# Graph network: gated edge messages, node update, normalised convolution, layer norm

A Trainium2 kernel in raw Bass, and a series of changes to it. Each change is traced through the code, then its result is given.

The first pass takes 98 groups of 1024 edges: the gpsimd queue gathers node rows, the tensor engine transposes them and runs the message matmuls, the scalar engine applies Gelu and Tanh, and the vector engine gates the messages and adds each 80-node window into `acc1`. Finished blocks of 128 nodes are updated and normalised beside the edge groups, and their rows go to `x1s_table` and stay in `x_nat`. The second pass takes 32 turns of three groups and one of two; in each full turn two groups use gathered rows and one is summed by dense matmuls through `ps_pair`, `dense_b` and `ps_bt`. Once the sums of a part of one or two blocks are complete, `block2` copies them to `agg_t` on the scalar engine, multiplies them into `ps_bn` on the tensor engine and normalises them on the vector engine. Every engine runs its own instruction stream, and counted semaphores such as `s_hot_d`, `s_cells`, `s_win3`, `s_acc2` and `s_fin` order them.

## The inputs

The reference program's inputs, by name, type and shape:

~~~text
x: float32 [6250, 96]
src: int32 [100000]
dst: int32 [100000]
edge_attr_32: float32 [100000, 32]
edge_weight: float32 [100000]
L0_gnn_mW1: float32 [128, 96]
L0_gnn_mb1: float32 [96]
L0_gnn_mW2: float32 [96, 96]
L0_gnn_mb2: float32 [96]
L0_gnn_gW1: float32 [128, 96]
L0_gnn_gb1: float32 [96]
L0_gnn_gW2: float32 [96, 1]
L0_gnn_gb2: float32 [1]
L0_gnn_uW1: float32 [192, 96]
L0_gnn_ub1: float32 [96]
L0_gnn_uW2: float32 [96, 96]
L0_gnn_ub2: float32 [96]
L0_gnn_ln_g: float32 [96]
L0_gnn_ln_b: float32 [96]
L1_gnn_W: float32 [96, 96]
L1_gnn_b: float32 [96]
~~~

## The kernel

This version passes the check below. Parts that the changes do not touch are left out, as marked.

~~~python
import concourse.bass as bass
from concourse import mybir
from contextlib import ExitStack
P = 128
N, E = 6250, 100000
ND, ED = 96, 32
TG = 8
GE = TG * P
TURNS = -(-E // (2 * GE))
NG = 2 * TURNS
NT = NG * TG
NB = -(-N // P)
NP = NB * P
W = 80
NW = -(-NP // W)
AW = NP + 2 * W
VC = ND + 2
HC = 2 * ND
SLOTS = 8
ROUNDS = NG // SLOTS
LEFT = NG % SLOTS
LAG = 2
LAST = 4
REST = NT - -(-E // P)
SQUASH_AFTER = (0, 3)
WD = 12
HH = -(-NB // 2)
HW = HH * WD
TW = TG * WD
TURN = 3
NTURN = NG // TURN
MIXED = NTURN * TURN
DENSE = list(range(0, MIXED, TURN))
GATHERED = [g for g in range(NG) if g not in DENSE]
DT = NTURN * TG
WCH = 26
EPS = 1e-5
ROOT_SEED = float(0x5F3759DF)
def second_pass():
    turns = [[TURN * q + 1, TURN * q + 2, TURN * q] for q in range(NTURN)] + [list(range(MIXED, NG))]
    order = [g for turn in turns for g in turn]
    place = {g: n for n, g in enumerate(order)}
    added = {g: q for q, turn in enumerate(turns) for g in turn}
    parts = []
    for b in [0] + list(range(1, NB, 2)):
        n = 1 if b == 0 else 2
        needs = range(min(2 * (b + n - 1) + 3, NG))
        parts.append((b, n, max(added[g] for g in needs), max(place[g] for g in needs) + 1))
    return turns, place, parts
TURNS2, PLACE, PARTS = second_pass()
assert ND + ED == P and NB == TURNS and SLOTS % 2 == 0 and LEFT == 2
def gnn_kernel(nc, t, out):
    fp32, i32, bf16 = mybir.dt.float32, mybir.dt.int32, mybir.dt.bfloat16
    ALU = mybir.AluOpType
    ACT = mybir.ActivationFunctionType
    AX = mybir.AxisListType.X
    ds = bass.ds
    x1s_table = nc.dram_tensor("x1s_table", [NP, ND], fp32, kind="Internal").ap()
    ctx = ExitStack()
    with ctx:
        def sb(name, shape, dt=fp32):
            return ctx.enter_context(nc.sbuf_tensor(name, shape, dt))
        def sem(name):
            return ctx.enter_context(nc.semaphore(name))
# ... lines 65 to 154 left out
        def psum(name):
            return ctx.enter_context(nc.psum_tensor(name, [P, 512], fp32))
        def psum_pair(name):
            return ctx.enter_context(nc.psum_tensor(name, [P, 2, 512], fp32))
# ... lines 159 to 226 left out
        def at(eng, place):
            return place if isinstance(place, int) else eng.snap(place)
        def wait(eng, s, count):
            if not isinstance(count, int) or count > 0:
                eng.wait_ge(s, count)
        def run_pass(eng, step_fn, block_a=None, block_b=None, even=None, odd=None, ahead=False, end=None, close=None, finish=None, usual=None):
            def second_part(b):
                if block_b is not None:
                    block_b(b)
            def beside(g):
                lag = even if g % 2 == 0 else odd
                return None if lag is None or g // 2 < lag else g // 2 - lag
            if ahead:
                step_fn(0, 0, True, None)
                eng.wait_ge(s_steer, 1)
            first = 1 if ahead else 0
            hard = eng.value_load(steer[0:1, 3 * NG:3 * NG + 1], min_val=0, max_val=NG * NW)
            with eng.If(hard < 1):
                if usual is not None:
                    usual()
                else:
                    for g in range(first, NG):
                        step_fn(g // SLOTS, g % SLOTS, True, beside(g))
                if end is not None:
                    end()
            with eng.Else():
                for v in range(first, SLOTS):
                    step_fn(0, v, False, None)
                with eng.Fori(1, ROUNDS) as k:
                    for v in range(SLOTS):
                        step_fn(k, v, False, None)
                for v in range(LEFT):
                    step_fn(ROUNDS, v, False, None)
                if close is not None:
                    close()
                if block_a is not None:
                    block_a(0)
                    with eng.Fori(1, NB) as b:
                        block_a(b)
                        second_part(b - 1)
                    second_part(NB - 1)
                if finish is not None:
                    finish()
        def group_rows(k, v):
            last = isinstance(k, int) and SLOTS * k + v == NG - 1
            return 16 * (TG * (k + 1) - (REST if last else 0))
        def spaced(items):
            return items + [None] * (TG // 2 - len(items))
# ... lines 275 to 277 left out
        def flat(ap):
            return ap.rearrange("p a b -> p (a b)")
        WTS = [(w1[:, 0:ND], t["mW1"]), (w1[:, ND:HC], t["gW1"]),
# ... lines 281 to 293 left out
        def _(sp):
# ... lines 295 to 300 left out
            sp.dma_start(dst_i[:, :], t["dst_t"]).then_inc(s_dst, 16)
            sp.dma_start(weight[:, :], t["weight_t"]).then_inc(s_dst, 16)
            for dst, src in WTS[N_W1:]:
                sp.dma_start(dst, src).then_inc(s_wts, 16)
# ... lines 305 to 307 left out
            def end1():
                for m in range(1, LAST, 2):
                    sp.wait_ge(s_xs, NB - LAST + m + 1)
                    sp.dma_start(x1s_view[:, NB - LAST + m, :], x_nat[:, NB - LAST + m, :]).then_inc(s_xsw, 16)
                for first, n, _, _ in PARTS:
                    for m in range(n):
                        sp.wait_ge(s_y, first + m + 1)
                        sp.dma_start(out_view[:, first + m, :], y[:, m, :]).then_inc(s_out, 16)
# ... lines 316 to 320 left out
        def _(pool):
            def gathers(g, slot, table, rows_sem):
                last = g == NG - 1
                for k in range(TG - (REST if last else 0)):
                    nc.gpsimd.indirect_dma_start(
                        out=rows[slot][:, k, :], out_offset=None, in_=table,
                        in_offset=bass.IndirectOffsetOnAxis(ap=idx[:, TG * g + k:TG * g + k + 1], axis=0)).then_inc(
                            rows_sem[slot], 16)
            def const(ins):
                ins.then_inc(s_const, 1)
                return 1
            n_const = 0
            pool.wait_ge(s_idx[0], 16)
            gathers(0, 0, t["x_nat"], s_rows)
            n_const += const(nc.gpsimd.memset(ident[:, :], 0.0))
            n_const += const(nc.gpsimd.memset(ones[:, :], 1.0))
            n_const += const(nc.gpsimd.memset(ones_b[:, :], 1.0))
            n_const += const(nc.gpsimd.iota(iota_i[:, :], [[1, HW]], base=0, channel_multiplier=0))
            n_const += const(nc.gpsimd.iota(win_i[:, :], [[W, NW]], base=0, channel_multiplier=0))
            n_const += const(nc.gpsimd.iota(due_i[:, :], [[0, 1]], base=-P // 2, channel_multiplier=P // 2))
            pool.wait_ge(s_const, n_const)
            n_const += const(nc.gpsimd.affine_select(out=ident[:, :], in_=ident[:, :], compare_op=ALU.not_equal, fill=1.0,
                                                     base=0, pattern=[[-1, P]], channel_multiplier=1))
            n_const += const(nc.gpsimd.affine_select(out=before[:, :], in_=ones[:, 0:NG], compare_op=ALU.is_gt, fill=0.0,
                                                     base=0, pattern=[[1, NG]], channel_multiplier=-1))
            n_const += const(nc.gpsimd.affine_select(out=pick_w[:, :], in_=ones[:, 0:1], compare_op=ALU.is_gt, fill=0.0,
                                                     base=-ND, pattern=[[0, 1]], channel_multiplier=1))
            assert n_const == N_CONST
            for g in range(1, NG):
                if TG * g == IDX_FIRST:
                    pool.wait_ge(s_idx[1], 16)
                if g >= SLOTS:
                    pool.wait_ge(s_xt, 2 * (g - SLOTS) + 2)
                gathers(g, g % SLOTS, t["x_nat"], s_rows)
            pool.wait_ge(s_steer, 1)
            hard = pool.value_load(steer[0:1, 3 * NG:3 * NG + 1], min_val=0, max_val=NG * NW)
            pool.wait_ge(s_xt, 2 * NG)
            with pool.If(hard < 1):
                pool.wait_ge(s_xsw, 16 * NB)
                for i, g in enumerate(GATHERED):
                    if i >= SLOTS:
                        pool.wait_ge(s_acc2, PLACE[GATHERED[i - SLOTS]] + 1)
                    gathers(g, i % SLOTS, x1s_table, s_rows2)
            with pool.Else():
                pool.wait_ge(s_xsw, 16 * NB)
                for g in range(NG):
                    if g >= SLOTS:
                        pool.wait_ge(s_acc2, g - SLOTS + 1)
                    gathers(g, g % SLOTS, x1s_table, s_rows2)
        @block.tensor
        def _(pe):
            pe.wait_ge(s_const, N_CONST)
            pe.wait_ge(s_spread, 1)
            nc.tensor.matmul(ps_bn[:, 0:3 * NG + 1], ones[0:NG, :], spread[:, :], start=True, stop=True).then_inc(s_bcast, 1)
            pe.wait_ge(s_spread8, 1)
            nc.tensor.matmul(ps_bt[:, 0:DT], ones[0:NG, :], spread8[:, :], start=True, stop=True)
            nc.tensor.transpose(ps_bt[0:TW, DT:DT + NG], flat(node8[:, :, :]), ident[0:NG, 0:NG]).then_inc(s_bcast8, 1)
            def window(g, u, easy, lhs, rws, acc_sem, win_sem, far_hot_sem, far_win_sem):
                wait(pe, acc_sem, g)
                for k in range(TG):
                    mm = nc.tensor.matmul(ps_win[0:rws, 0:W], lhs[:, k, :], hot[u][:, k, :],
                                          start=(k == 0), stop=(k == TG - 1))
                mm.then_inc(win_sem, 1)
                if easy:
                    return
                more = pe.value_load(steer[0:1, ds(NG + g, 1)], min_val=0, max_val=NW - 1)
                with pe.If(more > 0):
                    done = pe.value_load(steer[0:1, ds(2 * NG + g, 1)], min_val=0, max_val=NW * NG)
                    with pe.Fori(1, more + 1) as w:
                        pe.wait_ge(far_hot_sem, done + w)
                        for k in range(TG):
                            mm = nc.tensor.matmul(ps_win[0:rws, 0:W], lhs[:, k, :], far_hot[:, k, :],
                                                  start=(k == 0), stop=(k == TG - 1))
                        mm.then_inc(far_win_sem, 1)
            def window1(g, u, easy):
                pe.wait_ge(s_vals, g + 1)
                window(g, u, easy, vals[u], VC, s_acc, s_win, s_far_hot, s_far_win)
            def transposes(k, v):
                g = SLOTS * k + v
                pe.wait_ge(s_rows[v], group_rows(k, v))
                for m in range(TG):
                    if m % 4 == 0:
                        wait(pe, s_feat, 2 * g - 1 + m // 4)
                    mm = nc.tensor.transpose(ps_xt[m // 4][0:ND, P * (m % 4):P * (m % 4 + 1)], rows[v][:, m, :], ident[:, :])
                    if m % 4 == 3:
                        mm.then_inc(s_xt, 1)
            def step1(k, v, easy, b):
                g, u = SLOTS * k + v, v % 2
                if isinstance(g, int) and g == 0:
                    transposes(0, 0)
                if not (isinstance(g, int) and g >= NG - 2):
                    transposes(k + (v + 1) // SLOTS, (v + 1) % SLOTS)
                beside = ([] if b is None else [None, lambda: block1b(b)] if u == 0 else
                          [lambda: agg(b, 1, 2 * b + 3, b - 2), None, lambda: upd_in(b, 1, *place(b)), lambda: upd_out(b, 1, place(b)[0])])
                for j, also in enumerate(spaced(beside)):
                    if j == 0:
                        if isinstance(g, int) and g == 0:
                            pe.wait_ge(s_w1, W1_LANDED)
                            pe.wait_ge(s_bias, 1)
                        pe.wait_ge(s_edge[u], 16 * (SLOTS // 2 * k + v // 2 + 1))
                    if j % 2 == 0:
                        pe.wait_ge(s_feat, 2 * g + j // 2 + 1)
                    wait(pe, s_gelu, 4 * g + j - 1)
                    nc.tensor.matmul(ps_hid[j % 2][:, 0:2 * HC], ones_b[:, :], flat(b1_split[:, :, :]), start=True, stop=False)
                    for q in range(2):
                        m = 2 * j + q
                        mm = nc.tensor.matmul(ps_hid[j % 2][:, HC * q:HC * (q + 1)], feat[u][:, P * m:P * (m + 1)], w1[:, :],
                                              start=False, stop=(q == 1))
                    mm.then_inc(s_pre, 1)
                    if also is not None:
                        also()
                    if u == 0 and j == 0 and not (isinstance(g, int) and g == 0):
                        window1(g - 2, 0, easy)
                    if isinstance(g, int) and g == NG - 2 and j == 1:
                        transposes(k, v + 1)
                if u == 0 and not (isinstance(g, int) and g == 0):
                    window1(g - 1, 1, easy)
            def place(b):
                if isinstance(b, int) and b > NB - LAST:
                    return b - (NB - LAST), NB - LAST
                return 0, b
            def agg(b, n, added, copied):
                pe.wait_ge(s_acc, added)
                if isinstance(b, int) and b == 0:
                    pe.wait_ge(s_wts, WTS_LANDED)
                    pe.wait_ge(s_nodes, 32)
                    pe.wait_ge(s_fill, 1)
                wait(pe, s_xstc, copied)
                nc.tensor.matmul(ps_bt[0:ND, 0:P * n], mw2[:, :], acc1[0:ND + 1, ds(P * b, P * n)],
                                 start=True, stop=True).then_inc(s_agg, n)
            def upd_in(b, n, slot, read):
                pe.wait_ge(s_aggc, b + n)
                nc.tensor.matmul(ps_bt[0:ND, P * n:2 * P * n], uw1x[:, :], x_t[:, ds(P * b, P * n)], start=True, stop=False)
                nc.tensor.matmul(ps_bt[0:ND, P * n:2 * P * n], uw1a[:, :], agg_t[:, 0:P * n],
                                 start=False, stop=True).then_inc(s_upre, n)
                wait(pe, s_updr, read)
                pe.wait_ge(s_wsum, b + n)
                for m in range(n):
                    nc.tensor.matmul(ps_bn[:, VC * (slot + m) + ND:VC * (slot + m) + ND + 1], wsum[ND:VC, P * m:P * (m + 1)],
                                     pick_w[ND:VC, :], start=True, stop=True)
            def upd_out(b, n, slot):
                pe.wait_ge(s_ugelu, b + n)
                for m in range(n):
                    nc.tensor.matmul(ps_bn[:, VC * (slot + m):VC * (slot + m) + ND], upd_t[:, P * m:P * (m + 1)], uw2[:, :],
                                     start=True, stop=True).then_inc(s_upd, 1)
            def block1a(b):
                agg(b, 1, NG, b - 1)
                upd_in(b, 1, 0, b)
                upd_out(b, 1, 0)
            def close1():
                window1(NG - 2, 0, False)
                window1(NG - 1, 1, False)
            def end1():
                window1(NG - 2, 0, True)
                window1(NG - 1, 1, True)
                agg(NB - 2, 2, NG, NB - LAST - 1)
                upd_in(NB - 2, 2, *place(NB - 2))
                upd_out(NB - 2, 2, place(NB - 2)[0])
                block1b(NB - LAST - 1)
                pe.wait_ge(s_xstc, NB - LAST)
                pe.wait_ge(s_xs, NB)
                for m in range(LAST):
                    nc.tensor.transpose(ps_bt[0:ND, P * m:P * (m + 1)], x_nat[:, NB - LAST + m, :], ident[:, :]).then_inc(s_xst, 1)
            def block1b(b, easy=True):
                wait(pe, s_xstc, b)
                pe.wait_ge(s_xs, b + 1)
                nc.tensor.transpose(ps_bt[0:ND, 2 * P:3 * P], x_nat[:, b, :] if easy else xs[:, :], ident[:, :]).then_inc(s_xst, 1)
            run_pass(pe, step1, block1a, lambda b: block1b(b, False), ahead=True, even=LAG + 3, odd=LAG, end=end1, close=close1)
            def step2(k, v, easy, b):
                g, u = SLOTS * k + v, v % 2
                pe.wait_ge(s_rows2[v], group_rows(k, v))
                pe.wait_ge(s_hot2, g + 1)
                window(g, u, easy, rows[v], ND, s_acc2, s_win2[u], s_far_hot2, s_far_win2)
            def block2(b, n=1):
                pe.wait_ge(s_sum2, b + n)
                wait(pe, s_finr, b)
                for m in range(n):
                    nc.tensor.matmul(ps_bn[:, VC * m:VC * m + ND], agg_t[:, P * m:P * (m + 1)], w_gcn[:, :],
                                     start=True, stop=True).then_inc(s_fin, 1)
            def dense2(d):
                for k in range(TG):
                    if k % (TG // 2) == 0:
                        pe.wait_ge(s_hot_d, 2 * d + 2 * k // TG + 1)
                    wait(pe, s_cellc, TG * d + k - 1)
                    for m in range(2):
                        mm = nc.tensor.matmul(ps_pair[k % 2][:, m, 0:HW], hot_low[:, k, :], hot_place[:, 2 * k + m, :],
                                              start=True, stop=True)
                    mm.then_inc(s_cells, 1)
                    if k == TG - 3:
                        for b, n, ready, _ in PARTS:
                            if ready == d - 1:
                                block2(b, n)
                if d == 0:
                    pe.wait_ge(s_xs, NB)
                    pe.wait_ge(s_xstc, NB)
                wait(pe, s_rowsumc, d)
                pe.wait_ge(s_cellc, TG * (d + 1))
                for c in range(NB):
                    mm = nc.tensor.matmul(ps_bt[0:TW, 0:ND], wide[:, TW * c:TW * (c + 1)],
                                          x_nat[:, c, :], start=(c == 0), stop=(c == NB - 1))
                mm.then_inc(s_rowsum, 1)
            def place_sums(d, n, col):
                pe.wait_ge(s_rowsumc, d + 1)
                pe.wait_ge(s_hot_n, d + 1)
                nc.tensor.matmul(ps_win[0:ND, W * col:W * (col + 1)], sum_rows[:, :], hot_node[:, :],
                                 start=True, stop=True).then_inc(s_win3, 1)
            def gathered_sums(i, n, col):
                pe.wait_ge(s_rows2[i % SLOTS], group_rows(i // SLOTS, i % SLOTS) - (16 * REST if i == len(GATHERED) - 1 else 0))
                pe.wait_ge(s_hot2, i + 1)
                if col == 0:
                    wait(pe, s_acc2, n)
                for k in range(TG):
                    mm = nc.tensor.matmul(ps_win[0:ND, W * col:W * (col + 1)], rows[i % SLOTS][:, k, :], hot[i % 2][:, k, :],
                                          start=(k == 0), stop=(k == TG - 1))
                mm.then_inc(s_win3, 1)
            def usual2():
                for q, turn in enumerate(TURNS2):
                    if q < NTURN:
                        dense2(q)
                    else:
                        for b, n, ready, _ in PARTS:
                            if ready == q - 1:
                                block2(b, n)
                    for col, g in enumerate(turn):
                        if g in DENSE:
                            place_sums(q, PLACE[g], col)
                        else:
                            gathered_sums(GATHERED.index(g), PLACE[g], col)
                for b, n, ready, _ in PARTS:
                    if ready == NTURN:
                        block2(b, n)
            run_pass(pe, step2, block2, usual=usual2)
        @block.scalar
        def _(act):
            def copy_rows(g, u):
                for m in range(2):
                    act.wait_ge(s_xt, 2 * g + m + 1)
                    nc.scalar.activation(feat[u][0:ND, 4 * P * m:4 * P * (m + 1)], ps_xt[m][0:ND, :], ACT.Copy).then_inc(s_feat, 1)
            def step1(k, v, easy, b):
                g, u = SLOTS * k + v, v % 2
                if isinstance(g, int) and g == 0:
                    copy_rows(0, 0)
                if not (isinstance(g, int) and g >= NG - 2):
                    copy_rows(g + 1, 1 - u)
                wait(act, s_vals, g - 1)
                beside = ([] if b is None else [None, lambda: block1b(b)] if u == 0 else
                          [lambda: copy_sums(b, 1), None, lambda: upd_gelu(b, 1)])
                for j, also in enumerate(spaced(beside)):
                    act.wait_ge(s_pre, 4 * g + j + 1)
                    nc.scalar.activation(flat(hid[u][:, 2 * j:2 * j + 2, :]), ps_hid[j % 2][:, 0:2 * HC], ACT.Gelu).then_inc(s_gelu, 1)
                    if j == (0 if isinstance(g, int) and g == NG - 1 else SQUASH_AFTER[u]) and not (isinstance(g, int) and g == 0):
                        squash1(g - 1, 1 - u)
                    if isinstance(g, int) and g == NG - 2 and j == 1:
                        copy_rows(g + 1, 1 - u)
                    if also is not None:
                        also()
                if not (isinstance(g, int) and g >= NG - 2):
                    act.dma_start(feat[u][ND:P, :], edge_view[:, ds(g + 2, 1), :].rearrange("p o c -> p (o c)")).then_inc(s_edge[u], 16)
            def squash1(g, u):
                act.wait_ge(s_logit, g + 1)
                nc.scalar.activation(squash[u][:, :], logit[u][:, :], ACT.Tanh, bias=half_gb2[:, :], scale=0.5).then_inc(s_squash, 1)
            def copy_sums(b, n):
                wait(act, s_upd, b)
                act.wait_ge(s_agg, b + n)
                nc.scalar.activation(agg_t[:, 0:P * n], ps_bt[0:ND, 0:P * n], ACT.Copy).then_inc(s_aggc, n)
                nc.scalar.activation(wsum[ND:VC, 0:P * n], acc1[ND:VC, ds(P * b, P * n)], ACT.Copy).then_inc(s_wsum, n)
            def upd_gelu(b, n):
                act.wait_ge(s_upre, b + n)
                nc.scalar.activation(upd_t[0:ND, 0:P * n], ps_bt[0:ND, P * n:2 * P * n], ACT.Gelu).then_inc(s_ugelu, n)
            def block1a(b):
                copy_sums(b, 1)
                upd_gelu(b, 1)
            def close1():
                squash1(NG - 1, 1)
            def end1():
                squash1(NG - 1, 1)
                copy_sums(NB - 2, 2)
                upd_gelu(NB - 2, 2)
                block1b(NB - LAST - 1)
                for m in range(0, LAST, 2):
                    act.wait_ge(s_xs, NB - LAST + m + 1)
                    act.dma_start(x1s_view[:, NB - LAST + m, :], x_nat[:, NB - LAST + m, :]).then_inc(s_xsw, 16)
                act.wait_ge(s_xst, NB)
                nc.scalar.activation(acc1[0:ND, P * (NB - LAST):P * NB], ps_bt[0:ND, 0:P * LAST], ACT.Copy).then_inc(s_xstc, LAST)
            def block1b(b, easy=True):
                b = at(act, b)
                act.wait_ge(s_xs, b + 1)
                act.dma_start(x1s_view[:, ds(b, 1), :], x_nat[:, ds(b, 1), :] if easy else xs[:, :].rearrange("p (o c) -> p o c", o=1)).then_inc(s_xsw, 16)
                act.wait_ge(s_xst, b + 1)
                nc.scalar.activation(acc1[0:ND, ds(P * b, P)], ps_bt[0:ND, 2 * P:3 * P], ACT.Copy).then_inc(s_xstc, 1)
            run_pass(act, step1, block1a, lambda b: block1b(b, False), ahead=True, even=LAG + 3, odd=LAG, end=end1, close=close1)
            def step2(k, v, easy, b):
                pass
            def block2(b, added, n=1):
                act.wait_ge(s_acc2, added)
                wait(act, s_fin, b)
                nc.scalar.activation(agg_t[:, 0:P * n], acc1[0:ND, ds(P * b, P * n)], ACT.Copy).then_inc(s_sum2, n)
            def block2b(b):
                b = at(act, b)
                act.wait_ge(s_y, b + 1)
                act.dma_start(out_view[:, ds(b, 1), :], y[:, 0:1, :]).then_inc(s_out, 16)
            def dense2(d):
                wait(act, s_rowsum, d)
                for k in range(TG):
                    act.wait_ge(s_cells, TG * d + k + 1)
                    nc.scalar.activation(dense_b[:, :, :, k, :], ps_pair[k % 2][:, :, 0:HW].rearrange("p h (c j) -> p h c j", j=WD), ACT.Copy).then_inc(s_cellc, 1)
                    if k == 1:
                        for b, n, ready, added in PARTS:
                            if ready == d - 1:
                                block2(b, added, n)
                act.wait_ge(s_rowsum, d + 1)
                wait(act, s_win3, TURN * d)
                nc.scalar.activation(sum_rows[:, :], ps_bt[0:TW, 0:ND], ACT.Copy).then_inc(s_rowsumc, 1)
            def usual2():
                for q in range(NTURN):
                    dense2(q)
                for b, n, ready, added in PARTS:
                    if ready >= NTURN - 1:
                        block2(b, added, n)
            run_pass(act, step2, lambda b: block2(b, NG), block2b, usual=usual2)
            act.wait_ge(s_out, 16 * NB)
        @block.vector
        def _(dve):
            nc.vector.memset(b1_split[:, :, :], 0.0)
            nc.vector.memset(rin[:, :], 1.0)
            nc.vector.memset(chosen[:, :], 0.0)
            nc.vector.memset(upd_t[ND:ND + 1, :], 1.0).then_inc(s_fill, 1)
            chain = [0]
            def link(ins):
                chain[0] += 1
                ins.then_inc(s_chain, 1)
                dve.wait_ge(s_chain, chain[0])
            by_turn = lambda a: a[:, 0:MIXED].rearrange("p (x r) -> p x r", r=TURN)[:, :, 0:1]
# ... lines 654 to 677 left out
            nc.vector.scalar_tensor_tensor(spread[:, 3 * NG:3 * NG + 1], over[:, :], is_dense[:, :], spread[:, 3 * NG:3 * NG + 1],
                                           ALU.mult, ALU.add)
            nc.vector.tensor_scalar(spread[:, 2 * NG:3 * NG], before[0:NG, :], extra[:, :], None, ALU.mult).then_inc(s_spread, 1)
            own = lambda a: a[:, 0:MIXED].rearrange("p (x r) -> p x r", r=TURN)
            nc.vector.tensor_tensor(spread8[:, :].rearrange("p (x k) -> p x k", k=TG),
# ... lines 683 to 713 left out
            def column(ap):
                return ap.rearrange("p (k o) -> p k o", o=1)
# ... lines 716 to 730 left out
            nc.vector.drain()
            nc.vector.tensor_scalar(cell[:, :, 1:2], cell[:, :, 0:1], float(-HW), None, ALU.add).then_inc(s_bcast8, 1)
            def over_window(ap):
                return ap.rearrange("p (k o) -> p k o", o=1).to_broadcast([P, TG, W])
            def one_hot(place, rel):
                return nc.vector.tensor_tensor(
                    place[:, :, :], over_window(rel),
                    places_ps[:, 0:W].rearrange("p (o w) -> p o w", o=1).to_broadcast([P, TG, W]), ALU.is_equal)
            def weigh_hot(place, g, easy):
                if easy:
                    by = weight_ps[:, TG * (g % WCH):TG * (g % WCH + 1)]
                else:
                    by = weight[:, ds(TG * g, TG)]
                return nc.vector.tensor_tensor(place[:, :, :], place[:, :, :], over_window(by), ALU.mult)
            def take_window(acc, rws, g, u, easy, win_sem, win_count, acc_sem, far_hot_sem, far_win_sem, weigh):
# ... lines 746 to 750 left out
                if easy:
                    added.then_inc(acc_sem, 1)
                    return
                more = dve.value_load(steer[0:1, ds(NG + g, 1)], min_val=0, max_val=NW - 1)
# ... lines 755 to 773 left out
            def rsqrt(n):
# ... lines 775 to 779 left out
                for _ in range(3):
# ... lines 781 to 784 left out
                    nc.vector.drain()
                    nc.vector.scalar_tensor_tensor(r, s, 1.5, r, ALU.add, ALU.mult)
                nc.vector.drain()
            def window1(g, u, easy):
                take_window(acc1, VC, g, u, easy, s_win, g + 1, s_acc, s_far_hot, s_far_win, False)
            def gate1(g, u):
                dve.wait_ge(s_squash, g + 1)
                nc.vector.tensor_scalar(gate_ps[u], squash[u][:, :], 0.5, 0.5, ALU.mult, ALU.add)
                nc.vector.drain()
                nc.vector.tensor_copy(vals[u][:, :, ND:ND + 1], column(gate_ps[u]))
                nc.vector.tensor_tensor(vals[u][:, :, 0:ND], hid[u][:, :, 0:ND],
                                        column(gate_ps[u]).to_broadcast([P, TG, ND]), ALU.mult).then_inc(s_vals, 1)
            def step1(k, v, easy, b):
                g, u = SLOTS * k + v, v % 2
                if u == 0 and not (isinstance(g, int) and g == 0):
                    gate1(g - 1, 1)
                if not (isinstance(g, int) and g < 2):
                    window1(g - 2, u, easy)
                one_hot(hot[u], dst_rel[:, ds(TG * g, TG)])
                nc.vector.tensor_tensor(vals[u][:, :, ND + 1:VC], column(weight[:, ds(TG * g, TG)]),
                                        column(places_ps[:, 0:1]).to_broadcast([P, TG, 1]), ALU.add)
                if u == 1:
                    gate1(g - 1, 0)
                if b is not None and not (isinstance(b, int) and b == NB - LAST):
                    block1a(b)
                dve.wait_ge(s_gelu, 4 * g + 4)
                nc.vector.tensor_tensor(prod[:, :, :], hid[u][:, :, ND:HC],
                                        gw2_ps.rearrange("p (o c) -> p o c", o=1).to_broadcast([P, TG, ND]), ALU.mult)
                nc.vector.drain()
                nc.vector.tensor_reduce(logit[u][:, :], prod[:, :, :], AX, ALU.add).then_inc(s_logit, 1)
            def close1(easy=False):
                gate1(NG - 1, 1)
                window1(NG - 2, 0, easy)
                window1(NG - 1, 1, easy)
            def block1(firsts, seconds, easy=True):
                row = lambda a, b: a[:, ds(b, 1), :].rearrange("p o c -> p (o c)")
                n_a, n_b = len(firsts), len(seconds)
                n = n_a + n_b
                nc.vector.drain()
                for m in range(n_b):
                    nc.vector.bn_stats(stats[:, n_a + m, :], h2[:, m, :])
                if n_a:
                    these = ds(firsts[0], n_a)
                    if isinstance(firsts[0], int) and firsts[0] == 0:
                        dve.wait_ge(s_nodes, 32)
                    dve.wait_ge(s_upd, firsts[-1] + 1)
# ... lines 831 to 835 left out
                    nc.vector.tensor_tensor(x1b[:, these, :], x_nat[:, these, :],
                                            ln_b[:, :].rearrange("p (o c) -> p o c", o=1).to_broadcast([P, n_a, ND]), ALU.add)
                nc.vector.drain()
                for m in range(n_a):
# ... lines 840 to 850 left out
                for m, b in enumerate(seconds):
                    root_b = root[:, n_a + m:n_a + m + 1]
                    if not easy:
                        wait(dve, s_xst, b)
                        wait(dve, s_xsw, 16 * b)
                    nc.vector.tensor_scalar(row(x_nat, b) if easy else xs[:, :], h2_c[:, m, :], root_b, dinv[:, ds(b, 1)], ALU.mult,
                                            ALU.mult).then_inc(s_xs, 1)
                for m, b in enumerate(seconds):
                    root_b = root[:, n_a + m:n_a + m + 1]
# ... lines 860 to 862 left out
                for m, b in enumerate(firsts):
                    nc.vector.scalar_tensor_tensor(h2[:, m, :], h_g[:, m, :], root[:, m:m + 1], row(x1b, b), ALU.mult, ALU.add)
            def block1a(b, easy=True):
                block1([b], [] if isinstance(b, int) and b == 0 else [b - 1], easy)
            def finish1():
                block1([], [NB - 1], False)
            def end1():
                close1(True)
                last = list(range(NB - LAST, NB))
                block1(last, [NB - LAST - 1])
                block1([], last)
            run_pass(dve, step1, lambda b: block1a(b, False), ahead=True, even=LAG + 1, end=end1, close=close1, finish=finish1)
            dve.wait_ge(s_xstc, NB)
            def step2(k, v, easy, b):
                g, u = SLOTS * k + v, v % 2
                one_hot(hot[u], dst_rel[:, ds(TG * g, TG)])
                nc.vector.drain()
                weigh_hot(hot[u], g, False).then_inc(s_hot2, 1)
                if not (isinstance(g, int) and g == 0):
                    take_window(acc1, ND, g - 1, 1 - u, easy, s_win2[1 - u], SLOTS // 2 * k + v // 2 + u, s_acc2, s_far_hot2, s_far_win2, True)
            def close2(easy=False):
                take_window(acc1, ND, NG - 1, 1, easy, s_win2[1], TURNS, s_acc2, s_far_hot2, s_far_win2, True)
            def dense2(d, m):
                g = DENSE[d]
                ks = range(TG // 2 * m, TG // 2 * (m + 1))
                wait(dve, s_cells, TG * (d - 1) + ks[-1] + 1)
                for k in ks:
                    nc.vector.tensor_scalar(hot_low[:, k, :], places_ps[:, 0:P], src_low[:, TG * d + k:TG * d + k + 1],
                                            weight[:, TG * g + k:TG * g + k + 1], ALU.is_equal, ALU.mult)
                cells = cell[:, TG * d + ks[0]:TG * d + ks[-1] + 1, :].rearrange("p k (h o) -> p (k h) o", o=1)
                nc.vector.tensor_tensor(hot_place[:, 2 * ks[0]:2 * ks[-1] + 2, :], cells.to_broadcast([P, TG, HW]),
                                        places_ps.rearrange("p (o w) -> p o w", o=1).to_broadcast([P, TG, HW]),
                                        ALU.is_equal).then_inc(s_hot_d, 1)
            def node2(d):
                nc.vector.tensor_scalar(hot_node[:, :], places_ps[0:TW, 0:W], node_of[:, DENSE[d]:DENSE[d] + 1], None,
                                        ALU.is_equal).then_inc(s_hot_n, 1)
            def gathered2(i, g):
                if i == 0 or g // WCH != GATHERED[i - 1] // WCH:
                    nc.vector.drain()
                    these = weight[:, TG * WCH * (g // WCH):min(NT, TG * WCH * (g // WCH + 1))]
                    nc.vector.tensor_copy(weight_ps[:, 0:these.shape[1]], these)
                one_hot(hot[i % 2], dst_rel[:, TG * g:TG * (g + 1)])
                nc.vector.drain()
                weigh_hot(hot[i % 2], g, True).then_inc(s_hot2, 1)
            def first_node(g):
                return dve.value_load(steer[0:1, g:g + 1], min_val=0, max_val=NP - 1)
            def usual2():
                for m in range(2):
                    dense2(0, m)
                for q, turn in enumerate(TURNS2):
                    if q < NTURN:
                        node2(q)
                    for g in turn:
                        if g not in DENSE:
                            gathered2(GATHERED.index(g), g)
                    for b, n, ready, _ in PARTS:
                        if ready == q - 1:
                            block2(list(range(b, b + n)))
                    if q + 1 < NTURN:
                        for m in range(2):
                            dense2(q + 1, m)
                    nodes = [first_node(g) for g in turn]
                    nc.vector.drain()
                    for col, g in enumerate(turn):
                        if col:
                            nc.vector.drain()
                        else:
                            dve.wait_ge(s_win3, PLACE[turn[-1]] + 1)
                        node = nodes[col]
                        nc.vector.tensor_tensor(acc1[0:ND, ds(node, W)], acc1[0:ND, ds(node, W)], ps_win[0:ND, W * col:W * (col + 1)],
                                                ALU.add).then_inc(s_acc2, 1)
                for b, n, ready, _ in PARTS:
                    if ready == NTURN:
                        block2(list(range(b, b + n)))
            def block2(blocks):
                n = len(blocks)
                nc.vector.drain()
                for m, b in enumerate(blocks):
                    if m == 0:
                        dve.wait_ge(s_fin, blocks[-1] + 1)
                    nc.vector.scalar_tensor_tensor(h[:, m, :], ps_bn[:, VC * m:VC * m + ND], dinv[:, ds(b, 1)],
                                                   x1b[:, ds(b, 1), :].rearrange("p o c -> p (o c)"),
                                                   ALU.mult, ALU.add).then_inc(s_finr, 1)
                nc.vector.drain()
                for m in range(n):
                    nc.vector.bn_stats(stats[:, m, :], h[:, m, :])
                nc.vector.drain()
                for m in range(n):
                    nc.vector.bn_aggr(mv[:, m, :], stats[:, m, :])
                nc.vector.drain()
                nc.vector.tensor_scalar(rin[:, 0:n].rearrange("p (k o) -> p k o", o=1), mv[:, 0:n, 1:2], EPS, None, ALU.add)
                rsqrt(n)
                wait(dve, s_out, 16 * blocks[0])
                for m in range(n):
                    nc.vector.tensor_scalar(y[:, m, :], h[:, m, :], mv[:, m, 0:1], root[:, m:m + 1], ALU.subtract,
                                            ALU.mult).then_inc(s_y, 1)
            run_pass(dve, step2, lambda b: block2([b]), close=close2, usual=usual2)
N_CONST = 9
IDX_FIRST = 2 * TG
def kernel(**inputs):
# ... lines 963 to 967 left out
    EPAD = NT * P
    def by_tile(v, fill):
        full = np.full((EPAD,), fill, v.dtype)
        full[:E] = v
        return full.reshape(NT, P).T
# ... lines 973 to 995 left out
    t = {k[3:]: nc.dram_tensor(k, v.shape, mb.dt.from_np(v.dtype), kind="ExternalInput").ap() for k, v in arrays.items()}
    out = nc.dram_tensor("out_nodes", (NP, ND), mb.dt.float32, kind="ExternalOutput").ap()
# ... lines 998 to 1001 left out
~~~

## The check

Each version is built for the chip and then run in the instruction-level simulator with its race detector on. The run must end, and the outputs must be finite and agree with the reference within bounds. A version can fail by a data race (a PSUM bank conflict among them), a semaphore race, a deadlock, NaN or inf, wrong values, a read of memory that it has not written, or a refusal by the build. The simulator fills memory that was never written with NaN and refuses most reads of bytes that still belong to an earlier tile.

## Change 1, to the kernel above

~~~diff
--- before.py
+++ after.py
@@ -506,10 +506,6 @@
                         mm = nc.tensor.matmul(ps_pair[k % 2][:, m, 0:HW], hot_low[:, k, :], hot_place[:, 2 * k + m, :],
                                               start=True, stop=True)
                     mm.then_inc(s_cells, 1)
-                    if k == TG - 3:
-                        for b, n, ready, _ in PARTS:
-                            if ready == d - 1:
-                                block2(b, n)
                 if d == 0:
                     pe.wait_ge(s_xs, NB)
                     pe.wait_ge(s_xstc, NB)
@@ -537,10 +533,9 @@
                 for q, turn in enumerate(TURNS2):
                     if q < NTURN:
                         dense2(q)
-                    else:
-                        for b, n, ready, _ in PARTS:
-                            if ready == q - 1:
-                                block2(b, n)
+                    for b, n, ready, _ in PARTS:
+                        if ready == q - 1:
+                            block2(b, n)
                     for col, g in enumerate(turn):
                         if g in DENSE:
                             place_sums(q, PLACE[g], col)
@@ -624,18 +619,18 @@
                 for k in range(TG):
                     act.wait_ge(s_cells, TG * d + k + 1)
                     nc.scalar.activation(dense_b[:, :, :, k, :], ps_pair[k % 2][:, :, 0:HW].rearrange("p h (c j) -> p h c j", j=WD), ACT.Copy).then_inc(s_cellc, 1)
-                    if k == 1:
-                        for b, n, ready, added in PARTS:
-                            if ready == d - 1:
-                                block2(b, added, n)
                 act.wait_ge(s_rowsum, d + 1)
                 wait(act, s_win3, TURN * d)
                 nc.scalar.activation(sum_rows[:, :], ps_bt[0:TW, 0:ND], ACT.Copy).then_inc(s_rowsumc, 1)
             def usual2():
-                for q in range(NTURN):
-                    dense2(q)
+                for q in range(NTURN + 1):
+                    for b, n, ready, added in PARTS:
+                        if ready == q - 1:
+                            block2(b, added, n)
+                    if q < NTURN:
+                        dense2(q)
                 for b, n, ready, added in PARTS:
-                    if ready >= NTURN - 1:
+                    if ready == NTURN:
                         block2(b, added, n)
             run_pass(act, step2, lambda b: block2(b, NG), block2b, usual=usual2)
             act.wait_ge(s_out, 16 * NB)
@@ -926,8 +921,7 @@
                     for col, g in enumerate(turn):
                         if col:
                             nc.vector.drain()
-                        else:
-                            dve.wait_ge(s_win3, PLACE[turn[-1]] + 1)
+                        dve.wait_ge(s_win3, PLACE[g] + 1)
                         node = nodes[col]
                         nc.vector.tensor_tensor(acc1[0:ND, ds(node, W)], acc1[0:ND, ds(node, W)], ps_win[0:ND, W * col:W * (col + 1)],
                                                 ALU.add).then_inc(s_acc2, 1)
~~~

The change moves the tensor engine's `block2` after `dense2` and the scalar engine's before it, and makes the vector engine wait on `s_win3` per column. Two things are to be checked: whether a column of `ps_win` is read only when no matmul is writing that bank, and whether the scalar engine's `s_acc2` and `s_fin` waits can be met before its `dense2(q)` begins.

The columns of a turn lie side by side in `ps_win`: 240 fp32, or 960 bytes, within one 2048-byte bank. In turn 0 the tensor engine writes column 0 for g = 1 with eight matmuls, raising `s_win3` to 1, then column 1 for g = 2, then column 2 by `place_sums`. Its only wait for the vector engine's adds is `wait(pe, s_acc2, n)`, under `if col == 0:`.

The vector engine now waits for `PLACE[1] + 1`, which is 1, and reads columns 0 to 79. Nothing orders that read against the `place_sums` write to columns 160 to 239, also on partitions 0 to 95. The PSUM page of the Trainium skill states that a tensor-engine write and a vector-engine read of one bank and quadrant collide even on disjoint columns.

The scalar engine's waits can be met. For `ready == q - 1`, `added` is at most 3q, which turn q - 1 supplies, and `s_fin` at `b` comes from `block2` calls of earlier turns. The failure is the unordered use of the `ps_win` bank.

Verdict: it fails with a data race.

Result: the version failed with a data race.

~~~text
PsumBankConflict: PSUM bank conflict (core 0): DVE READ(ps_win) and the earlier PE WRITE(ps_win) both use PSUM bank 4, partitions 0-31, and nothing orders them: the earlier instruction is PE instruction #3120 and engine DVE is only synchronized with PE instructions through #3111. Two engines may not access one 2048-byte PSUM bank within the same 32-partition quadrant at the same time, reads included and whether or not their bytes overlap (here partitions 0-95 on PE and 0-95 on DVE): the bank is one single-ported RAM per partition and the hardware does not arbitrate. On trn2 the NEFF runs to completion and NRT reports TRAINIUM_NC_ERROR_TYPE_PSUM_COLLISION (NRT_EXEC_COMPLETED_WITH_ERR, code 1004), a colliding read can return corrupted data and a colliding Activation or DVE write is mostly dropped; measured for every pairing of a PE write, an Activation read or write and a DVE read or write in one block, clean across quadrants and across banks. Order the two with a semaphore wait, or put them on different banks. (neuron-cc's scheduler fences such pairs, in a pass concourse does not run; Tile serializes the accesses to each PSUM bank.)
[cut]
~~~

## Change 2, to the kernel above

~~~diff
--- before.py
+++ after.py
@@ -506,10 +506,6 @@
                         mm = nc.tensor.matmul(ps_pair[k % 2][:, m, 0:HW], hot_low[:, k, :], hot_place[:, 2 * k + m, :],
                                               start=True, stop=True)
                     mm.then_inc(s_cells, 1)
-                    if k == TG - 3:
-                        for b, n, ready, _ in PARTS:
-                            if ready == d - 1:
-                                block2(b, n)
                 if d == 0:
                     pe.wait_ge(s_xs, NB)
                     pe.wait_ge(s_xstc, NB)
@@ -537,10 +533,9 @@
                 for q, turn in enumerate(TURNS2):
                     if q < NTURN:
                         dense2(q)
-                    else:
-                        for b, n, ready, _ in PARTS:
-                            if ready == q - 1:
-                                block2(b, n)
+                    for b, n, ready, _ in PARTS:
+                        if ready == q - 1:
+                            block2(b, n)
                     for col, g in enumerate(turn):
                         if g in DENSE:
                             place_sums(q, PLACE[g], col)
@@ -624,18 +619,18 @@
                 for k in range(TG):
                     act.wait_ge(s_cells, TG * d + k + 1)
                     nc.scalar.activation(dense_b[:, :, :, k, :], ps_pair[k % 2][:, :, 0:HW].rearrange("p h (c j) -> p h c j", j=WD), ACT.Copy).then_inc(s_cellc, 1)
-                    if k == 1:
-                        for b, n, ready, added in PARTS:
-                            if ready == d - 1:
-                                block2(b, added, n)
                 act.wait_ge(s_rowsum, d + 1)
                 wait(act, s_win3, TURN * d)
                 nc.scalar.activation(sum_rows[:, :], ps_bt[0:TW, 0:ND], ACT.Copy).then_inc(s_rowsumc, 1)
             def usual2():
-                for q in range(NTURN):
-                    dense2(q)
+                for q in range(NTURN + 1):
+                    for b, n, ready, added in PARTS:
+                        if ready == q - 1:
+                            block2(b, added, n)
+                    if q < NTURN:
+                        dense2(q)
                 for b, n, ready, added in PARTS:
-                    if ready >= NTURN - 1:
+                    if ready == NTURN:
                         block2(b, added, n)
             run_pass(act, step2, lambda b: block2(b, NG), block2b, usual=usual2)
             act.wait_ge(s_out, 16 * NB)
~~~

The change runs each ready `block2` after `dense2` on the tensor engine and before `dense2` on the scalar engine. Two things are to be checked: whether the scalar engine's `s_acc2` and `s_fin` waits can be met while the tensor engine's `dense2(q)` still needs `s_cellc`, and whether the rewritten loops in `usual2` take every entry of `PARTS` once and in the same order.

For a part with `ready == q - 1`, `added` is at most 3q. The vector engine raises `s_acc2` to 3q at the end of its turn q - 1, after `s_win3` reaches 3q. The tensor engine gives that in turn q - 1, ahead of `dense2(q)`, using `sum_rows` from the scalar engine's `dense2(q - 1)`. The `s_fin` count `b` comes from parts with `ready` at most q - 2, whose `block2` the tensor engine issues in turn q - 1 or earlier. Neither wait needs `dense2(q)`, so the scalar engine passes both and goes on to supply its `s_cellc`.

`PARTS` holds block 0 and 24 pairs, 49 blocks, and its `ready` values rise strictly: 0, 2, 3, 4, 6, up to 31 and 32. On both engines q runs from 0 to 32 and takes `ready` 0 to 31; the closing loop takes 32. Each entry is taken once, in list order, which is also the vector engine's.

The vector engine's `s_fin` wait in turn q comes ahead of the hot tiles for `dense2(q + 1)`; those for `dense2(q)` were made in turn q - 1.

Verdict: it passes the check.

Result: the version passed the check.

## Change 3, on top of change 2

~~~diff
--- before.py
+++ after.py
@@ -533,9 +533,10 @@
                 for q, turn in enumerate(TURNS2):
                     if q < NTURN:
                         dense2(q)
-                    for b, n, ready, _ in PARTS:
-                        if ready == q - 1:
-                            block2(b, n)
+                    else:
+                        for b, n, ready, _ in PARTS:
+                            if ready == q - 1:
+                                block2(b, n)
                     for col, g in enumerate(turn):
                         if g in DENSE:
                             place_sums(q, PLACE[g], col)
~~~

The change puts the tensor engine's loop over `PARTS` in `usual2` under an `else`, so that it runs on turns without a `dense2`. Two things are to be checked: whether every entry of `PARTS` gets one `block2` on the tensor engine, and whether `s_fin` reaches the counts that the vector engine's `block2` and the scalar engine's copy into `agg_t` wait for.

`TURNS2` has 33 turns, and `q < NTURN` holds for turns 0 to 31. The tensor engine's `else` therefore runs at q = 32 alone, for `ready` 31, and the closing loop takes `ready` 32. `dense2` in the version it starts from has no `block2` call. Of the 25 entries of `PARTS`, the 23 with `ready` from 0 to 30 get no `block2` on the tensor engine, and `s_fin` stays at 0 through all the dense turns.

In turn 1 the vector engine reaches `block2` for block 0 and waits for `s_fin` at 1. Before that it raised `s_hot_d` by 2 for `dense2(0)` and by 2 for `dense2(1)`, in all 4. The hot tiles for `dense2(2)` come after this `block2` in its stream.

The tensor engine finishes turn 1, since the adds of turn 0 have brought `s_acc2` to 3, and enters `dense2(2)`. At k = 0 it waits for `s_hot_d` at 5 and has 4. Its first `block2` is in turn 32, behind that wait. The vector engine waits for `s_fin`, the tensor engine for `s_hot_d`, and neither can move.

Verdict: it deadlocks.

Result: the version deadlocked.

~~~text
DeadlockException: Deadlock detected!
simulate(): machine quiescent with 14 timeline(s) still parked — deadlock:
  Core 0: PE waits for DVE, DVE waits for PE.
  The program has branches, so an instruction said to be still to come may never run.
  Core 0: PE is stuck at I-13321 (EventSemaphore, just before kernel.py:506): s_hot_d (Sem161) is 4 and must be >= 5. DVE I-27608 (TensorTensor, kernel.py:889) would add 1, but comes 35 instructions after I-27572, where DVE is stuck; 59 more instructions would add to it.
  Core 0: DVE 
~~~

## Change 4, on top of change 2

~~~diff
--- before.py
+++ after.py
@@ -533,9 +533,10 @@
                 for q, turn in enumerate(TURNS2):
                     if q < NTURN:
                         dense2(q)
-                    for b, n, ready, _ in PARTS:
-                        if ready == q - 1:
-                            block2(b, n)
+                    else:
+                        for b, n, ready, _ in PARTS:
+                            if ready == q - 1:
+                                block2(b, n)
                     for col, g in enumerate(turn):
                         if g in DENSE:
                             place_sums(q, PLACE[g], col)
@@ -619,6 +620,10 @@
                 for k in range(TG):
                     act.wait_ge(s_cells, TG * d + k + 1)
                     nc.scalar.activation(dense_b[:, :, :, k, :], ps_pair[k % 2][:, :, 0:HW].rearrange("p h (c j) -> p h c j", j=WD), ACT.Copy).then_inc(s_cellc, 1)
+                    if k == 1:
+                        for b, n, ready, added in PARTS:
+                            if ready == d - 1:
+                                block2(b, added, n)
                 act.wait_ge(s_rowsum, d + 1)
                 wait(act, s_win3, TURN * d)
                 nc.scalar.activation(sum_rows[:, :], ps_bt[0:TW, 0:ND], ACT.Copy).then_inc(s_rowsumc, 1)
~~~

The change limits the tensor engine's `PARTS` loop in `usual2` to turns without a `dense2`, and adds a `block2` call at `k == 1` in the scalar engine's `dense2`. Two things are to be checked: whether each block's copy into `agg_t` and its `s_sum2` increment happen once, and whether the tensor engine issues a `block2` for every part so that `s_fin` reaches its awaited counts.

In the version it starts from, the scalar engine's `usual2` already calls `block2(b, added, n)` for `ready == q - 1` ahead of `dense2(q)`. The added lines call it again at k = 1 of that `dense2`. In turn 1 both calls take block 0: each waits for `s_acc2` at 3, copies to `agg_t[:, 0:P * n]` and raises `s_sum2`. The line that orders copies into `agg_t` is `wait(act, s_fin, b)`, and with `b` = 0 it emits nothing. The `s_rowsum` and `s_cells` waits between the calls follow from earlier scalar work, so no wait covers the first copy's completion. Two unordered writes of `agg_t` are a data race.

Both copies store the same `acc1` values, so on a chip this pair alone would leave `agg_t` right.

On the tensor engine the `else` leaves `block2` for `ready` 31 and 32 only, so `s_fin` stays at 0 and the vector engine's wait for 1 in turn 1 is never met. That second fault stops the tensor engine at `dense2(2)`, for want of `s_hot_d`; the second copy is issued at k = 1 of `dense2(1)`, before it.

Verdict: it fails with a data race.

Result: the version failed with a data race.

~~~text
RaceCondition: Single-core race (core 0)
WRITE(agg_t) without proper synchronization with prior op WRITE(agg_t) which is Activation instruction #1029, but this WRITE is only synchronized with Activation instructions through #1028.
Prior Instruction I-20062 : ACT Activation wait:S[s_acc2]>=3 out=[dt.float32@agg_t_set:[[256, 96], [1, 128]]] in=[dt.float32@acc1_set:[[6432, 96], [1, 128]], 0, 1, 0] func=ActivationFunctionType.Copy  update:S[s_sum2]++1
Current Instruction I-20069 : ACT Activation wait:S[s_acc2]>=3 out=[dt.float32@agg_t_set:[[256, 96], [1, 128]]] in=[dt.float32@acc1_set:[[6432, 96], [1, 128]], 0, 1, 0] func=ActivationFunctionType.Copy  update:S[s_sum2]++1
~~~

## Change 5, to the kernel above

~~~diff
--- before.py
+++ after.py
@@ -506,10 +506,6 @@
                         mm = nc.tensor.matmul(ps_pair[k % 2][:, m, 0:HW], hot_low[:, k, :], hot_place[:, 2 * k + m, :],
                                               start=True, stop=True)
                     mm.then_inc(s_cells, 1)
-                    if k == TG - 3:
-                        for b, n, ready, _ in PARTS:
-                            if ready == d - 1:
-                                block2(b, n)
                 if d == 0:
                     pe.wait_ge(s_xs, NB)
                     pe.wait_ge(s_xstc, NB)
@@ -537,10 +533,9 @@
                 for q, turn in enumerate(TURNS2):
                     if q < NTURN:
                         dense2(q)
-                    else:
-                        for b, n, ready, _ in PARTS:
-                            if ready == q - 1:
-                                block2(b, n)
+                    for b, n, ready, _ in PARTS:
+                        if ready == q - 1:
+                            block2(b, n)
                     for col, g in enumerate(turn):
                         if g in DENSE:
                             place_sums(q, PLACE[g], col)
~~~

The change moves the tensor engine's `block2` from `k == TG - 3` inside `dense2` to after it, leaving the scalar engine's call at `k == 1`. Two things are to be checked: whether the `s_fin` count that the scalar engine awaits at `k == 1` comes from a `block2` of an earlier turn, and whether the vector engine's wait on `s_fin` precedes nothing that this turn's `dense2` needs.

At k = 1 of `dense2(d)` the scalar engine takes the part with `ready == d - 1` and waits for `s_fin` at its first block `b`. The blocks below `b` belong to parts with `ready` at most d - 2, whose `block2` the tensor engine issues after `dense2(d - 1)` or an earlier one. At d = 1, `b` is 0 and there is no wait; at d = 3, `b` is 1, given in turn 1; at d = 4, `b` is 3, given in turn 3. The `s_acc2` count is at most 3d, from adds of turn d - 1. So the scalar engine passes k = 1 and goes on to raise `s_cellc` for the tensor engine's remaining cells.

The vector engine's turn q runs `node2`, `gathered2`, `block2` with its `s_fin` wait, then the hot tiles of `dense2(q + 1)`. `dense2(q)` wants `s_hot_d` at 2q + 1 and 2q + 2, which turn q - 1 gave. The tensor engine thus finishes `dense2(q)`, and its `block2` finds `s_sum2` raised at k = 1 and `s_finr` at `b` from earlier parts. `s_fin` then rises and releases the vector engine.

Verdict: it passes the check.

Result: the version passed the check.
